# A change to a kernel

A Trainium2 kernel in Tile for eight cores. Each change is traced through the code before it is run; then its result is given, and at the end why.

## The inputs

From the reference program:

~~~python
kernel_name = 'mk_prb_d1_jaxref_r8_7717f1'
~~~

The reference program's inputs, by name, type and shape, before any split over the cores:

~~~text
L0_attn_hidden_states: bfloat16 [2, 512, 256]
L0_attn_q_w: bfloat16 [256, 2048]
L0_attn_k_w: bfloat16 [256, 2048]
L0_attn_v_w: bfloat16 [256, 2048]
L0_attn_q_conv_w: bfloat16 [2048, 4]
L0_attn_k_conv_w: bfloat16 [2048, 4]
L0_attn_v_conv_w: bfloat16 [2048, 4]
L0_attn_f_w1: bfloat16 [256, 128]
L0_attn_f_w2: bfloat16 [128, 2048]
L0_attn_b_w: bfloat16 [256, 16]
L0_attn_A_log: bfloat16 [16]
L0_attn_dt_bias: bfloat16 [2048]
L0_attn_g_w1: bfloat16 [256, 128]
L0_attn_g_w2: bfloat16 [128, 2048]
L0_attn_g_b2: bfloat16 [2048]
L0_attn_o_norm_w: bfloat16 [128]
L0_attn_o_w: bfloat16 [2048, 256]
L0_ffn_SU_ug: bfloat16 [256]
L0_ffn_SU_dp: bfloat16 [1024]
L0_ffn_Wscale_ug: bfloat16 [2048]
L0_ffn_Wscale_dp: bfloat16 [256]
L0_ffn_W_up: bfloat16 [1024, 256]
L0_ffn_W_gate: bfloat16 [1024, 256]
L0_ffn_W_down: bfloat16 [256, 1024]
~~~

## The kernel

This version passes the check below.

~~~python
import contextlib
import numpy as np
import ml_dtypes
from concourse import mybir
import concourse.bass as bass
F32 = mybir.dt.float32
BF = mybir.dt.bfloat16
U16 = mybir.dt.uint16
ACT = mybir.ActivationFunctionType
ALU = mybir.AluOpType
GRP = ("core_b", "hbm")
P = 128
def input_shard_spec():
    col = (None, GRP)
    row = (GRP, None)
    a = "L0_attn_"
    f = "L0_ffn_"
    return {
        a + "hidden_states": ("core_a", None, None),
        a + "q_w": col, a + "k_w": col, a + "v_w": col,
        a + "q_conv_w": row, a + "k_conv_w": row, a + "v_conv_w": row,
        a + "f_w2": col, a + "g_w2": col, a + "b_w": col,
        a + "A_log": (GRP,), a + "dt_bias": (GRP,), a + "g_b2": (GRP,),
        a + "o_w": row,
        f + "SU_dp": (GRP,), f + "W_up": row, f + "W_gate": row,
    }
def _hadamard(n):
    h = np.ones((1, 1))
    while h.shape[0] < n:
        h = np.block([[h, h], [h, -h]])
    return h
def _consts():
    t = np.arange(P)
    segs = []
    for l in range(7):
        b = 1 << l
        up = (t // b) % 2 == 1
        ref = t // (2 * b) * 2 * b + b - 1
        m = np.zeros((P, P))
        for i in range(P):
            if up[i]:
                m[ref[i] + 1:i + 1, i] = 1
            elif l:
                m[i + 1:ref[i] + 1, i] = 1
            else:
                m[i, i] = 1
        segs.append(m)
    segs.append(np.triu(np.ones((P, P))))
    segs.append(np.tril(np.ones((P, P)), -1))
    seg = np.concatenate(segs, 1)
    r, c = t[:, None] % 32, np.arange(32)[None]
    masks = []
    for l in range(5):
        b = 1 << l
        masks.append((r // (2 * b) == c // (2 * b)) & ((r // b) % 2 == 1) & ((c // b) % 2 == 0))
    am = np.concatenate(masks, 1)
    pm = np.concatenate([(r // (2 << l) == c // (2 << l)) & ((c >> l) % 2 == 1) & ((r >> l) % 2 == 0) for l in range(5)] + [r == c], 1)
    eye32 = (r == c)
    had = _hadamard(256).reshape(2, P, 256).transpose(1, 0, 2).reshape(P, 512)
    main = np.concatenate([np.eye(P), eye32, am, had, np.eye(P) * 0.25], 1).astype(ml_dtypes.bfloat16)
    return main, seg.astype(ml_dtypes.bfloat16), pm.astype(np.uint16), np.repeat(_hadamard(4), P, 0).astype(np.float32)
def kernel(tc, ins, outs):
    nc = tc.nc
    A = {k[len("L0_attn_"):]: v for k, v in ins.items() if k.startswith("L0_attn_")}
    Fn = {k[len("L0_ffn_"):]: v for k, v in ins.items() if k.startswith("L0_ffn_")}
    out = outs[0]
    c_main, c_seg, c_pm, c_sgn = _consts()
    d_main = nc.inline_tensor(c_main, name="c_main")
    d_seg = nc.inline_tensor(c_seg, name="c_seg")
    d_pm = nc.inline_tensor(c_pm, name="c_pm")
    d_sgn = nc.inline_tensor(c_sgn, name="c_sgn")
    V, S, G, T = nc.vector, nc.scalar, nc.gpsimd, nc.tensor
    with tc.sbuf_pool(name="one", bufs=1) as one, tc.sbuf_pool(name="rot", bufs=2) as rot, \
            tc.sbuf_pool(name="ebuf", bufs=12) as ebuf, tc.sbuf_pool(name="kbuf", bufs=4) as kbuf, \
            tc.psum_pool(name="pe", bufs=2) as ppe, tc.psum_pool(name="plv", bufs=2) as plv, \
            tc.psum_pool(name="pmm", bufs=2) as pmm, tc.psum_pool(name="pblk", bufs=2) as pblk:
        share = {"base": "wd", "ev1": "diak", "ev2": "diaq", "ev3": "diav", "kq610": "wk", "kq611": "wq", "kq612": "wv", "kq613": "wup",
                 "et61": "prek"}
        def sb(name, shape, dt=BF):
            return one.tile(shape, dt, name=name, tag=share.get(name, name))
        def ptile(kind, shape=(P, 512), dt=F32, name="ps"):
            pool, tag = {"ep": (ppe, "ep"), "lv": (plv, "lv"), "mm": (pmm, "mm"), "blk": (pblk, "blk")}[kind]
            return pool.tile(list(shape), dt, name=name, tag=tag)
        def bc(ap, shape):
            return ap.broadcast_to(shape)
        def flat(ap):
            return ap.rearrange("p a b -> p (a b)")
        groups = {}
        def act(group, **kw):
            i = S.activation(**kw)
            groups.setdefault(group, []).append(getattr(i, "ins", i))
            return i
        def behind(*names):
            st = contextlib.ExitStack()
            for n in names:
                for i in groups.get(n, []):
                    st.enter_context(tc.issue_after(i))
            return st
        pl = S.preload_act_table_set("sqrt_and_others")
        groups["pls"] = [getattr(pl, "ins", pl)]
        x = sb("x", [P, 4, 256])
        xv = A["hidden_states"][0].rearrange("(t p) d -> p t d", p=P)
        nc.sync.dma_start(out=x[:, 0:2], in_=xv[:, 0:2])
        nc.sync.dma_start(out=x[:, 2:4], in_=xv[:, 2:4])
        cm = sb("cm", [P, c_main.shape[1]])
        nc.sync.dma_start(out=cm[:], in_=d_main[:, :])
        ident, eye32 = cm[:, 0:128], cm[:, 128:160]
        amask = cm[:, 160:320].rearrange("p (l j) -> p l j", l=5)
        had = cm[:, 320:832].rearrange("p (k d) -> p k d", k=2)
        identq = cm[:, 832:960]
        wup = sb("wup", [P, 2, 2, 256])
        nc.sync.dma_start(out=wup[:, 0], in_=Fn["W_up"].rearrange("(t p) d -> p t d", p=P))
        nc.sync.dma_start(out=wup[:, 1], in_=Fn["W_gate"].rearrange("(t p) d -> p t d", p=P))
        cw, W = {}, {}
        def load_w(n):
            W[n] = sb("w" + n, [P, 2, 512])
            nc.sync.dma_start(out=W[n][:], in_=A[n + "_w"].rearrange("(k p) n -> p k n", p=P))
        def load_cw(n):
            cw[n] = sb("cw" + n, [P, 4, 4])
            nc.sync.dma_start(out=cw[n][:], in_=A[n + "_conv_w"].rearrange("(h p) t -> p h t", p=P))
        fw1 = sb("fw1", [P, 2, 128])
        nc.sync.dma_start(out=fw1[:], in_=A["f_w1"].rearrange("(k p) n -> p k n", p=P))
        load_cw("k")
        load_w("k")
        fw2 = sb("fw2", [P, 512])
        nc.sync.dma_start(out=fw2[:], in_=A["f_w2"][:, :])
        dtb = sb("dtb", [1, 512])
        nc.sync.dma_start(out=dtb[:], in_=A["dt_bias"][:].rearrange("(o n) -> o n", o=1))
        load_cw("q")
        load_w("q")
        seg = sb("seg", [P, 9, 128])
        nc.sync.dma_start(out=seg[:], in_=d_seg[:, :].rearrange("p (l t) -> p l t", l=9))
        pm = sb("pm", [P, 6, 32], U16)
        nc.sync.dma_start(out=pm[:], in_=d_pm[:, :].rearrange("p (l j) -> p l j", l=6))
        load_cw("v")
        load_w("v")
        pid = nc.sync.partition_id()
        s_idx = pid % 4
        wsc = sb("wsc", [P, 2, 2])
        for ug in range(2):
            nc.sync.dma_start(out=wsc[:, ug], in_=Fn["Wscale_ug"][bass.ds(s_idx * 256 + ug * 1024, 256)].rearrange("(t p) -> p t", p=P))
        sgn = sb("sgn", [P, 4], F32)
        nc.sync.dma_start(out=sgn[:], in_=d_sgn[bass.ds(s_idx * 128, 128), :])
        wd = sb("wd", [P, 2, 1024])
        nc.sync.dma_start(out=wd[:], in_=Fn["W_down"].rearrange("(t p) i -> p t i", p=P))
        ow = sb("ow", [P, 4, 256])
        nc.sync.dma_start(out=ow[:], in_=A["o_w"].rearrange("(h p) d -> p h d", p=P))
        epsln = sb("epsln", [P, 1], F32)
        G.memset(epsln[:], 1e-5)
        su = sb("su", [P, 2])
        G.dma_start(out=su[:], in_=Fn["SU_ug"][:].rearrange("(k p) -> p k", p=P))
        onesr = sb("onesr", [1, P])
        G.memset(onesr[:], 1.0)
        pre = {n: sb(f"pre{n}", [P, 4, 516]) for n in "kqv"}
        for n in "kqv":
            G.memset(pre[n][:, :, 0:3], 0.0)
        ones = sb("ones", [P, 1])
        G.memset(ones[:], 1.0)
        alog = sb("alog", [P, 4])
        G.dma_start(out=alog[:], in_=A["A_log"][:].rearrange("(o n) -> o n", o=1).broadcast_to([P, 4]))
        bw = sb("bw", [P, 2, 4])
        G.dma_start(out=bw[:], in_=A["b_w"].rearrange("(k p) n -> p k n", p=P))
        gw1 = sb("gw1", [P, 2, 128])
        G.dma_start(out=gw1[:], in_=A["g_w1"].rearrange("(k p) n -> p k n", p=P))
        gw2 = sb("gw2", [P, 512])
        G.dma_start(out=gw2[:], in_=A["g_w2"][:, :])
        gb2 = sb("gb2", [P, 4])
        G.dma_start(out=gb2[:], in_=A["g_b2"][:].rearrange("(h p) -> p h", p=P))
        wdp = sb("wdp", [P, 2])
        G.dma_start(out=wdp[:], in_=Fn["Wscale_dp"][:].rearrange("(k p) -> p k", p=P))
        sudp = sb("sudp", [P, 2])
        G.dma_start(out=sudp[:], in_=Fn["SU_dp"][:].rearrange("(k p) -> p k", p=P))
        onw = sb("onw", [P, 1])
        G.dma_start(out=onw[:], in_=A["o_norm_w"][:].rearrange("(p o) -> p o", o=1))
        phalf = sb("phalf", [P, 8], F32)
        G.memset(phalf[:], 0.5)
        RB = [sb(f"RB{g}", [P, 8, 128]) for g in range(2)]
        PF = [sb(f"PF{g}", [P, 8, 128]) for g in range(2)]
        T64 = [sb(f"T64{g}", [64, 8, 64]) for g in range(2)]
        Pc = [sb(f"Pc{g}", [P, 8, 32]) for g in range(2)]
        for g in range(2):
            G.memset(Pc[g][:], 0.0)
            G.memset(RB[g][:], 0.0)
            G.memset(T64[g][:], 0.0)
            G.memset(PF[g][:], 0.0)
        xnT = sb("xnT", [P, 2, 512])
        st = sb("st", [P, 4, 6], F32)
        mv = sb("mv", [P, 4, 2], F32)
        rstd = sb("rstd", [P, 4], F32)
        xn = sb("xn", [P, 4, 256])
        for t in range(4):
            V.bn_stats(out=st[:, t], in_=x[:, t])
            V.bn_aggr(out=mv[:, t], in_=st[:, t])
        with behind("pls"):
            act("sqrt", out=rstd[:], in_=mv[:, :, 1], func=ACT.Sqrt, bias=epsln[:, 0:1])
        V.reciprocal(out=rstd[:], in_=rstd[:])
        for t in range(4):
            V.tensor_scalar(out=xn[:, t], in0=x[:, t], scalar1=mv[:, t, 0:1], scalar2=rstd[:, t:t + 1], op0=ALU.subtract, op1=ALU.mult)
        for k in range(2):
            tp = ptile("mm", dt=BF)
            for t in range(4):
                T.transpose(tp[:, t * 128:t * 128 + 128], xn[:, t, k * 128:k * 128 + 128], ident)
            if k:
                S.activation(out=xnT[:, k], in_=tp[:], func=ACT.Copy)
            else:
                V.tensor_copy(xnT[:, k], tp[:])
        wT = sb("wT", [P, 2, 2, 256])
        for ug in range(2):
            tp = ptile("blk", dt=BF)
            for k in range(2):
                for t in range(2):
                    T.transpose(tp[:, k * 256 + t * 128:k * 256 + t * 128 + 128], wup[:, ug, t, k * 128:k * 128 + 128], ident)
            S.activation(out=wT[:, :, ug], in_=tp[:].rearrange("p (k i) -> p k i", k=2), func=ACT.Copy)
        wp = sb("wp", [P, 2, 512])
        suh = sb("suh", [P, 2], F32)
        V.tensor_scalar(out=suh[:], in0=su[:], scalar1=1.0 / 16, scalar2=None, op0=ALU.mult)
        for m in range(2):
            ps = ptile("blk")
            for k in range(2):
                T.matmul(ps[:], lhsT=had[:, k, m * 128:m * 128 + 128], rhs=wT[:, k].rearrange("p u i -> p (u i)"), start=k == 0, stop=k == 1)
            S.activation(out=wp[:, m], in_=ps[:], func=ACT.Copy, scale=suh[:, m:m + 1])
        h1T = sb("h1T", [P, 512])
        ps = ptile("mm")
        for k in range(2):
            T.matmul(ps[:], lhsT=fw1[:, k], rhs=xnT[:, k], start=k == 0, stop=k == 1)
        V.tensor_copy(h1T[:], ps[:])
        spl = [sb(f"spl{c}", [P, 512]) for c in range(4)]
        with behind("sqrt"):
            for c in range(4):
                ps = ptile("ep" if c < 2 else "lv")
                T.matmul(ps[:], lhsT=h1T[:, c * 128:c * 128 + 128], rhs=fw2[:], start=True, stop=False)
                T.matmul(ps[:], lhsT=onesr[:], rhs=dtb[:], start=False, stop=True)
                act("softplus", out=spl[c][:], in_=ps[:], func=ACT.Softplus)
        dia = {n: sb(f"dia{n}", [P, 4, 4, 128]) for n in "kqv"}
        kT = [[sb(f"kT{g}{h}", [P, 256]) for h in range(4)] for g in range(2)]
        qT = [[sb(f"qT{g}{h}", [P, 256]) for h in range(4)] for g in range(2)]
        def mkdiag(n, h):
            V.tensor_tensor(out=dia[n][:, h], in0=bc(ident.unsqueeze(1), [P, 4, 128]), in1=bc(cw[n][:, h].unsqueeze(2), [P, 4, 128]), op=ALU.mult)
        def proj(n, h, g):
            ps = ptile("blk", (P, 256))
            for k in range(2):
                T.matmul(ps[:], lhsT=W[n][:, k, h * 128:h * 128 + 128], rhs=xnT[:, k, g * 256:g * 256 + 256], start=k == 0, stop=k == 1)
            if g == 0 and n == "k":
                V.tensor_copy(pre[n][:, h, 3 + 256 * g:259 + 256 * g], ps[:])
            else:
                S.activation(out=pre[n][:, h, 3 + 256 * g:259 + 256 * g], in_=ps[:], func=ACT.Copy)
        def conv(n, h, g, group):
            ps = ptile("lv" if g == 0 else "blk", (P, 256))
            for t in range(4):
                T.matmul(ps[:], lhsT=dia[n][:, h, t], rhs=pre[n][:, h, 256 * g + t:256 * g + t + 256], start=t == 0, stop=t == 3)
            dst = (kT if n == "k" else qT)[g][h]
            th = rot.tile([P, 256], BF, name="th", tag="th")
            act(group, out=th[:], in_=ps[:], func=ACT.Tanh, scale=0.5)
            V.scalar_tensor_tensor(out=dst[:], in0=th[:], scalar=1.0, in1=ps[:], op0=ALU.add, op1=ALU.mult)
        jobs = [(n, h) for h in range(4) for n in "kq"]
        def qk(g, group):
            for j in range(len(jobs) + 2):
                if j < len(jobs):
                    if g == 0:
                        mkdiag(*jobs[j])
                    proj(*jobs[j], g)
                if j >= 2:
                    conv(*jobs[j - 2], g, group)
        bet = sb("bet", [P, 16], F32)
        with behind("softplus"):
            qk(0, "siluA")
            ps = ptile("mm", (P, 16))
            for c in range(4):
                for k in range(2):
                    T.matmul(ps[:, c * 4:c * 4 + 4], lhsT=xnT[:, k, c * 128:c * 128 + 128], rhs=bw[:, k], start=k == 0, stop=k == 1)
            act("siluA", out=bet[:], in_=ps[:], func=ACT.Tanh, scale=0.5)
        V.tensor_scalar(out=bet[:], in0=bet[:], scalar1=0.5, scalar2=0.5, op0=ALU.mult, op1=ALU.add)
        nA = sb("nA", [P, 4], F32)
        ssq = [sb(f"ssq{g}", [P, 16], F32) for g in range(2)]
        bp = [sb(f"bp{g}", [P, 8], F32) for g in range(2)]
        nbp = [sb(f"nbp{g}", [P, 8], F32) for g in range(2)]
        irk = [sb(f"irk{g}", [P, 8], F32) for g in range(2)]
        weps = [sb(f"weps{g}", [P, 8], F32) for g in range(2)]
        Mb = [sb(f"Mb{g}", [P, 5, 8, 32]) for g in range(2)]
        def norms(g):
            for j, src, eng in ((0, kT, V), (1, qT, G)):
                ssp = ptile("mm", (P, 8))
                for h in range(4):
                    sq = rot.tile([P, 256], BF, name="sq", tag="sq%d" % j)
                    eng.tensor_tensor(out=sq[:], in0=src[g][h][:], in1=src[g][h][:], op=ALU.mult)
                    for c in range(2):
                        T.matmul(ssp[:, c * 4 + h:c * 4 + h + 1], lhsT=sq[:, c * 128:c * 128 + 128], rhs=ones[:], start=True, stop=True)
                V.tensor_scalar(out=ssq[g][:, j * 8:j * 8 + 8], in0=ssp[:], scalar1=4e-6, scalar2=None, op0=ALU.add)
                if j == 0:
                    V.reciprocal(out=bp[g][:], in_=ssq[g][:, 0:8])
                    V.tensor_tensor(out=bp[g][:], in0=bp[g][:], in1=bet[:, g * 8:g * 8 + 8], op=ALU.mult)
                    for l in range(5):
                        G.tensor_tensor(out=Mb[g][:, l], in0=bc(amask[:, l].unsqueeze(1), [P, 8, 32]), in1=bc(bp[g][:].unsqueeze(2), [P, 8, 32]), op=ALU.mult)
            G.tensor_scalar(out=nbp[g][:], in0=bp[g][:], scalar1=-1.0, scalar2=None, op0=ALU.mult)
            G.tensor_tensor(out=irk[g][:], in0=ssq[g][:, 0:8], in1=phalf[:], op=ALU.pow)
            G.tensor_scalar(out=weps[g][:], in0=ssq[g][:, 8:16], scalar1=1e-5 * 128, scalar2=None, op0=ALU.mult)
        kend = [sb(f"kend{g}", [P, 8, 128]) for g in range(2)]
        KQ6 = {}
        ET6 = {}
        def prep(g):
            exg = f"exp{g}"
            Al = [sb(f"A{g}{l}", [P, 8, 32]) for l in range(5)]
            def decay(h, sl, et):
                n = len(sl)
                ep = ptile("ep", (P, 2, n, 128))
                for c in range(2):
                    T.matmul(ep[:, c].rearrange("p l t -> p (l t)"), lhsT=spl[2 * g + c][:, h * 128:h * 128 + 128], rhs=seg[:, sl[0]:sl[0] + n].rearrange("p l t -> p (l t)"), start=True, stop=True)
                act(exg, out=et if sl[0] == 6 else et[:], in_=ep[:], func=ACT.Exp, scale=nA[:, h:h + 1])
            ET6[g] = sb(f"et6{g}", [P, 4, 2, 2, 128])
            ets = {}
            for sl in ((0, 1), (2, 3), (4, 5), (6, 7)):
                if sl[0] == 4:
                    yield
                for h in range(4):
                    ets[h, sl] = ET6[g][:, h] if sl[0] == 6 else ebuf.tile([P, 2, 2, 128], BF, name="et", tag="et")
                    decay(h, sl, ets[h, sl])
            for h in range(4):
                ets[h] = rot.tile([P, 2, 1, 128], BF, name="ete", tag="ete%d" % h)
                decay(h, (8,), ets[h])
            yield
            def scaled(h, sl):
                et = ets[h, sl]
                kq = kbuf.tile([P, 2, 2, 2, 128], BF, name="kq", tag="kq")
                for j, src in ((0, kT), (1, qT)):
                    s3 = src[g][h][:].rearrange("p (c o t) -> p c o t", c=2, o=1)
                    V.tensor_tensor(out=kq[:, j], in0=et[:], in1=bc(s3, [P, 2, 2, 128]), op=ALU.mult)
                return et, kq
            def take(l, ps):
                V.tensor_tensor(out=Al[l][:], in0=ps[:, :, 0:32], in1=Mb[g][:, l], op=ALU.mult)
                V.copy_predicated(Pc[g][:], bc(pm[:, l].unsqueeze(1), [P, 8, 32]), ps[:, :, 32:64])
            def blk(m):
                return slice(32 * m, 32 * m + 32)
            l0 = ptile("lv", (P, 8, 64))
            l1 = ptile("lv", (P, 8, 64))
            for h in range(4):
                et, kq = scaled(h, (0, 1))
                for c in range(2):
                    u = c * 4 + h
                    for m in range(4):
                        T.matmul(l0[blk(m), u, 0:32], lhsT=kq[:, 0, c, 0, blk(m)], rhs=kT[g][h][:, c * 128 + 32 * m:c * 128 + 32 * m + 32], start=True, stop=True, tile_position=(0, 32 * m))
                    for m in range(4):
                        T.matmul(l0[blk(m), u, 32:64], lhsT=kT[g][h][:, c * 128 + 32 * m:c * 128 + 32 * m + 32], rhs=kq[:, 1, c, 0, blk(m)], start=True, stop=True, tile_position=(0, 32 * m))
                    for m in range(4):
                        T.matmul(l1[blk(m), u], lhsT=kq[:, 0, c, 1, blk(m)], rhs=kq[:, :, c, 1, blk(m)], start=True, stop=True, tile_position=(0, 32 * m))
            take(0, l0)
            take(1, l1)
            def inverse_step(l, Tc, Rc):
                x1 = ptile("mm", (P, 8, 32))
                for u in range(8):
                    for m in range(4):
                        T.matmul(x1[blk(m), u], lhsT=Al[l][blk(m), u], rhs=Rc[blk(m), u], start=True, stop=True, tile_position=(32 * m, 32 * m))
                x1s = rot.tile([P, 8, 32], BF, name="x1s", tag="x1s")
                S.activation(out=x1s[:], in_=x1[:], func=ACT.Copy)
                d = ptile("mm", (P, 8, 32))
                for u in range(8):
                    for m in range(4):
                        T.matmul(d[blk(m), u], lhsT=x1s[blk(m), u], rhs=Tc[blk(m), u], start=True, stop=True, tile_position=(32 * m, 32 * m))
                Tn = sb(f"T{g}{l}", [P, 8, 32])
                V.tensor_tensor(out=Tn[:], in0=Tc[:], in1=d[:], op=ALU.subtract)
                Rn = sb(f"R{g}{l}", [P, 8, 32])
                V.transpose(out=flat(Rn[:]), in_=flat(Tn[:]))
                return Tn, Rn
            Tc = sb(f"T{g}0", [P, 8, 32])
            V.tensor_tensor(out=Tc[:], in0=bc(eye32.unsqueeze(1), [P, 8, 32]), in1=Al[0][:], op=ALU.subtract)
            Rc = sb(f"R{g}0", [P, 8, 32])
            V.transpose(out=flat(Rc[:]), in_=flat(Tc[:]))
            Tc, Rc = inverse_step(1, Tc, Rc)
            yield
            lv = [ptile("lv", (P, 8, 64)) for _ in range(2)]
            for h in range(4):
                et, kq = scaled(h, (2, 3))
                for c in range(2):
                    for i in range(2):
                        for m in range(4):
                            T.matmul(lv[i][blk(m), c * 4 + h], lhsT=kq[:, 0, c, i, blk(m)], rhs=kq[:, :, c, i, blk(m)], start=True, stop=True, tile_position=(0, 32 * m))
            for i in range(2):
                take(2 + i, lv[i])
                Tc, Rc = inverse_step(2 + i, Tc, Rc)
            yield
            l4 = ptile("lv", (P, 8, 64))
            l5 = ptile("lv", (P, 2, 8, 32))
            for h in range(4):
                et, kq = scaled(h, (4, 5))
                for c in range(2):
                    u = c * 4 + h
                    for m in range(4):
                        T.matmul(l4[blk(m), u], lhsT=kq[:, 0, c, 0, blk(m)], rhs=kq[:, :, c, 0, blk(m)], start=True, stop=True, tile_position=(0, 32 * m))
                    for p in range(2):
                        lo, hi = slice(64 * p, 64 * p + 32), slice(64 * p + 32, 64 * p + 64)
                        T.matmul(l5[lo, 0, u], lhsT=kq[:, 0, c, 1, lo], rhs=kq[:, 1, c, 1, hi], start=True, stop=True, tile_position=(0, 64 * p))
                        T.matmul(l5[hi, 0, u], lhsT=kq[:, 0, c, 1, hi], rhs=kq[:, 0, c, 1, lo], start=True, stop=True, tile_position=(0, 64 * p + 32))
                    for m in range(4):
                        tk = slice(c * 128 + 32 * m, c * 128 + 32 * m + 32)
                        T.matmul(l5[blk(m), 1, u], lhsT=kT[g][h][:, tk], rhs=qT[g][h][:, tk], start=True, stop=True, tile_position=(0, 32 * m))
            take(4, l4)
            Tc, Rc = inverse_step(4, Tc, Rc)
            A5 = sb(f"A5{g}", [P, 8, 32])
            V.tensor_copy(A5[:], l5[:, 0])
            V.copy_predicated(Pc[g][:], bc(pm[:, 5].unsqueeze(1), [P, 8, 32]), l5[:, 1])
            yield
            l6 = ptile("lv", (P, 8, 64))
            for h in range(4):
                et = ets[h, (6, 7)]
                KQ6[g, h] = kq = sb(f"kq6{g}{h}", [P, 2, 2, 2, 128])
                k3 = kT[g][h][:].rearrange("p (c o t) -> p c o t", c=2, o=1)
                q3 = qT[g][h][:].rearrange("p (c t) -> p c t", c=2)
                V.tensor_tensor(out=kq[:, 0], in0=et, in1=bc(k3, [P, 2, 2, 128]), op=ALU.mult)
                V.tensor_tensor(out=kq[:, 1, :, 0, 64:128], in0=et[:, :, 0, 64:128], in1=q3[:, :, 64:128], op=ALU.mult)
                G.tensor_tensor(out=kq[:, 1, :, 1], in0=et[:, :, 1], in1=q3, op=ALU.mult)
                for c in range(2):
                    u = c * 4 + h
                    T.matmul(l6[64:128, u], lhsT=kq[:, 0, c, 0, 64:128], rhs=kq[:, 0, c, 0, 0:64], start=True, stop=True, tile_position=(0, 64))
                    T.matmul(l6[0:64, u], lhsT=kq[:, 0, c, 0, 0:64], rhs=kq[:, 1, c, 0, 64:128], start=True, stop=True, tile_position=(0, 0))
            Rb = sb(f"Rb{g}", [P, 8, 32])
            V.tensor_tensor(out=Rb[:], in0=Rc[:], in1=bc(bp[g][:].unsqueeze(2), [P, 8, 32]), op=ALU.mult)
            x5 = ptile("mm", (P, 8, 32))
            for u in range(8):
                for p in range(2):
                    lo, hi = slice(64 * p, 64 * p + 32), slice(64 * p + 32, 64 * p + 64)
                    T.matmul(x5[lo, u], lhsT=A5[hi, u], rhs=Rb[hi, u], start=True, stop=True, tile_position=(64 * p + 32, 64 * p))
                    T.matmul(x5[hi, u], lhsT=A5[hi, u], rhs=Rb[hi, u], start=True, stop=True, tile_position=(64 * p + 32, 64 * p + 32))
            x5s = rot.tile([P, 8, 32], BF, name="x1s", tag="x1s")
            S.activation(out=x5s[:], in_=x5[:], func=ACT.Copy)
            for m in (2, 3, 0, 1):
                (V if m > 1 else G).tensor_copy(RB[g][blk(m), :, blk(m)], Rb[blk(m)])
            for m in range(2):
                S.activation(out=T64[g][blk(m), :, blk(m)], in_=Tc[blk(m)], func=ACT.Copy)
            d5 = ptile("mm", (P, 8, 32))
            for u in range(8):
                for p in range(2):
                    lo, hi = slice(64 * p, 64 * p + 32), slice(64 * p + 32, 64 * p + 64)
                    T.matmul(d5[lo, u], lhsT=Tc[lo, u], rhs=x5s[lo, u], start=True, stop=True, tile_position=(64 * p, 64 * p))
                    T.matmul(d5[hi, u], lhsT=x5s[lo, u], rhs=Tc[lo, u], start=True, stop=True, tile_position=(64 * p, 64 * p + 32))
            A6 = sb(f"A6{g}", [P, 8, 64])
            V.tensor_copy(A6[64:128], l6[64:128])
            for p in (1, 0):
                lo, hi = slice(64 * p, 64 * p + 32), slice(64 * p + 32, 64 * p + 64)
                V.tensor_tensor(out=RB[g][lo, :, hi], in0=d5[lo], in1=bc(nbp[g][lo].unsqueeze(2), [32, 8, 32]), op=ALU.mult)
            S.activation(out=T64[g][32:64, :, 0:32], in_=d5[32:64], func=ACT.Copy, scale=-1.0)
            x6 = ptile("lv", (P, 8, 64))
            for u in range(8):
                T.matmul(x6[0:64, u], lhsT=A6[64:128, u], rhs=RB[g][64:128, u, 64:128], start=True, stop=True, tile_position=(64, 0))
            x6s = sb(f"x6s{g}", [64, 8, 64])
            S.activation(out=x6s[:], in_=x6[0:64], func=ACT.Copy)
            d6 = ptile("lv", (P, 8, 64))
            for u in range(8):
                T.matmul(d6[0:64, u], lhsT=T64[g][0:64, u], rhs=x6s[:, u], start=True, stop=True, tile_position=(0, 0))
            V.tensor_tensor(out=RB[g][0:64, :, 64:128], in0=d6[0:64], in1=bc(nbp[g][0:64].unsqueeze(2), [64, 8, 64]), op=ALU.mult)
            S.activation(out=PF[g][0:64, :, 64:128], in_=l6[0:64], func=ACT.Copy)
            for m in range(4):
                G.tensor_copy(PF[g][blk(m), :, blk(m)], Pc[g][blk(m)])
            for p in range(2):
                lo, hi = slice(64 * p, 64 * p + 32), slice(64 * p + 32, 64 * p + 64)
                G.tensor_copy(PF[g][lo, :, hi], A5[lo])
            ke = []
            for h in range(4):
                et = ets[h]
                k_ = rot.tile([P, 2, 128], BF, name="ke", tag="ke%d" % h)
                G.tensor_tensor(out=k_[:], in0=et[:, :, 0], in1=kT[g][h][:].rearrange("p (c t) -> p c t", c=2), op=ALU.mult)
                ke.append(k_)
            for c in range(2):
                tp = ptile("mm", (P, 4, 128), BF)
                for h in range(4):
                    T.transpose(tp[:, h], ke[h][:, c], ident)
                S.activation(out=kend[g][:, c * 4:c * 4 + 4], in_=tp[:], func=ACT.Copy)
            yield
        norms(0)
        with behind("softplus"):
            act("nA", out=nA[:], in_=alog[:], func=ACT.Exp)
            V.tensor_scalar(out=nA[:], in0=nA[:], scalar1=-1.0, scalar2=None, op0=ALU.mult)
        p0 = prep(0)
        with behind("softplus"):
            next(p0)
            qk(1, "half1")
            next(p0)
            for _ in range(4):
                next(p0)
            norms(1)
            p1 = prep(1)
            next(p1)
            next(p1)
        wscf = sb("wscf", [P, 2, 2], F32)
        G.tensor_copy(wscf[:], wsc[:])
        hgb = sb("hgb", [P, 4], F32)
        G.tensor_scalar(out=hgb[:], in0=gb2[:], scalar1=0.5, scalar2=None, op0=ALU.mult)
        vv = [sb(f"vv{c}", [P, 512]) for c in range(4)]
        vp = [sb(f"vp{c}", [P, 4, 128]) for c in range(4)]
        gat = sb("gat", [P, 4, 512])
        gmT = sb("gmT", [P, 512])
        hT = sb("hT", [P, 2, 512])
        for h in range(4):
            mkdiag("v", h)
        def vconv(c):
            ps = ptile("blk")
            for h in range(4):
                for t in range(4):
                    T.matmul(ps[:, h * 128:h * 128 + 128], lhsT=pre["v"][:, h, c * 128 + t:c * 128 + t + 128], rhs=dia["v"][:, h, t], start=t == 0, stop=t == 3)
            act("siluB", out=vv[c][:], in_=ps[:], func=ACT.Silu)
            g, cc = c // 2, c % 2
            G.tensor_tensor(out=vp[c][:], in0=vv[c][:].rearrange("p (h v) -> p h v", h=4), in1=bc(irk[g][:, cc * 4:cc * 4 + 4].unsqueeze(2), [P, 4, 128]), op=ALU.mult)
        for g in range(2):
            for h in range(4):
                proj("v", h, g)
        ps = ptile("blk")
        for k in range(2):
            T.matmul(ps[:], lhsT=gw1[:, k], rhs=xnT[:, k], start=k == 0, stop=k == 1)
        S.activation(out=gmT[:], in_=ps[:], func=ACT.Copy)
        with behind("softplus"):
            for h in range(4):
                ps = ptile("blk")
                T.matmul(ps[:], lhsT=gw2[:, h * 128:h * 128 + 128], rhs=gmT[:], start=True, stop=True)
                act("siluB", out=gat[:, h], in_=ps[:], func=ACT.Tanh, scale=0.5, bias=hgb[:, h:h + 1])
        with behind("softplus"):
            next(p1)
        with behind("exp0", "exp1", "nA", "siluA", "half1"):
            for c in range(4):
                vconv(c)
            for t in range(2):
                sg = rot.tile([P, 512], BF, name="sg", tag="sg")
                ps = ptile("blk")
                for m in range(2):
                    T.matmul(ps[:], lhsT=wp[:, m, 256 + t * 128:256 + t * 128 + 128], rhs=xnT[:, m], start=m == 0, stop=m == 1)
                act("siluB", out=sg[:], in_=ps[:], func=ACT.Silu, scale=wscf[:, 1, t:t + 1])
                ps = ptile("blk")
                for m in range(2):
                    T.matmul(ps[:], lhsT=wp[:, m, t * 128:t * 128 + 128], rhs=xnT[:, m], start=m == 0, stop=m == 1)
                V.scalar_tensor_tensor(out=hT[:, t], in0=ps[:], scalar=wscf[:, 0, t:t + 1], in1=sg[:], op0=ALU.mult, op1=ALU.mult)
        with behind("siluB"):
            pl = S.preload_act_table_set("natural_log_exp_and_others")
            groups["pl1"] = [getattr(pl, "ins", pl)]
        state = [None]
        us = {}
        rs = {0: (vp[0], None)}
        def scan_res(c):
            g, cc = c // 2, c % 2
            Sb = state[0]
            r = rot.tile([P, 4, 128], BF, name="r", tag="r")
            rs[c] = r, Sb
            if c < 3:
                dd[c] = sb(f"dd{c}", [P, 4, 128])
                G.tensor_tensor(out=dd[c][:], in0=bc(ident.unsqueeze(1), [P, 4, 128]), in1=bc(ET6[g][:, :, cc, 1, 127:128], [P, 4, 128]), op=ALU.mult)
            ps = ptile("mm")
            for h in range(4):
                T.matmul(ps[:, h * 128:h * 128 + 128], lhsT=KQ6[g, h][:, 0, cc, 1], rhs=Sb[:, h], start=True, stop=True)
            V.tensor_tensor(out=r[:], in0=vp[c][:], in1=ps[:].rearrange("p (h v) -> p h v", h=4), op=ALU.subtract)
        dd = {}
        def scan_state(c):
            g, cc = c // 2, c % 2
            r, Sb = rs[c]
            ps = ptile("mm")
            for h in range(4):
                T.matmul(ps[:, h * 128:h * 128 + 128], lhsT=RB[g][:, cc * 4 + h], rhs=r[:, h], start=True, stop=True)
            u = sb(f"u{c}", [P, 4, 128])
            S.activation(out=flat(u[:]), in_=ps[:], func=ACT.Copy)
            us[c] = u, Sb
            if c < 3:
                ps = ptile("mm")
                for h in range(4):
                    if c:
                        T.matmul(ps[:, h * 128:h * 128 + 128], lhsT=dd[c][:, h], rhs=Sb[:, h], start=True, stop=False)
                    T.matmul(ps[:, h * 128:h * 128 + 128], lhsT=kend[g][:, cc * 4 + h], rhs=u[:, h], start=c == 0, stop=True)
                Sn = sb(f"S{c}", [P, 4, 128])
                S.activation(out=flat(Sn[:]), in_=ps[:], func=ACT.Copy)
                state[0] = Sn
        ev = [sb(f"ev{c}", [P, 8, 256]) for c in range(4)]
        base = sb("base", [P, 4, 256], F32)
        def scan_out(c):
            g, cc = c // 2, c % 2
            u, Sb = us[c]
            po = ptile("blk", (P, 4, 128))
            for h in range(4):
                if c:
                    T.matmul(po[:, h], lhsT=Sb[:, h], rhs=KQ6[g, h][:, 1, cc, 1], start=True, stop=False)
                T.matmul(po[:, h], lhsT=u[:, h], rhs=PF[g][:, cc * 4 + h], start=c == 0, stop=True)
            sq = rot.tile([P, 4, 128], BF, name="osq", tag="osq")
            S.activation(out=flat(sq[:]), in_=flat(po[:]), func=ACT.Square)
            og = rot.tile([P, 4, 128], BF, name="og", tag="og")
            V.scalar_tensor_tensor(out=og[:], in0=gat[:, :, c * 128:c * 128 + 128], scalar=1.0, in1=po[:], op0=ALU.add, op1=ALU.mult)
            pn = ptile("mm", (P, 4))
            for h in range(4):
                T.matmul(pn[:, h:h + 1], lhsT=sq[:, h], rhs=ones[:], start=True, stop=True)
            fac = rot.tile([P, 4], F32, name="fac", tag="fac")
            V.scalar_tensor_tensor(out=fac[:], in0=pn[:], scalar=1.0 / 128, in1=weps[g][:, cc * 4:cc * 4 + 4], op0=ALU.mult, op1=ALU.add)
            S.activation(out=fac[:], in_=fac[:], func=ACT.Ln)
            S.activation(out=fac[:], in_=fac[:], func=ACT.Exp, scale=-0.5)
            y = sb(f"y{c}", [P, 256])
            acc = base[:, c]
            for hh in range(2):
                py = ptile("blk", (P, 2, 256))
                for i in range(2):
                    h = 2 * hh + i
                    T.matmul(py[:, i], lhsT=og[:, h], rhs=owp[:, h], start=True, stop=True)
                for i in range(2):
                    h = 2 * hh + i
                    nx = y if h == 3 else rot.tile([P, 256], F32, name="acc", tag="acc")
                    V.scalar_tensor_tensor(out=nx[:], in0=py[:, i], scalar=fac[:, h:h + 1], in1=acc, op0=ALU.mult, op1=ALU.add)
                    acc = nx[:]
            with tc.collective(replica_groups=[list(range(8))], shared_outs=[ev[c][:]], sems=1) as cc_:
                (recv,) = cc_.sems
                cc_.remote_dma_broadcast_einops(ev[c][:], y[:], remote_sem=recv, repeat="R p f -> S p R f")
                cc_.wait_inc(recv, 16, acquire=[ev[c][:]])
        def final(c):
            for b in range(2):
                ps = ptile("lv", (P, 256))
                for r in range(4):
                    T.matmul(ps[:], lhsT=ident, rhs=ev[c][:, b * 4 + r], start=r == 0, stop=r == 3)
                fo = rot.tile([P, 256], BF, name="fo", tag="fo%d" % b)
                if b:
                    V.tensor_copy(fo[:], ps[:])
                else:
                    S.activation(out=fo[:], in_=ps[:], func=ACT.Copy)
                (nc.sync if b else S).dma_start(out=out[b, c * 128:c * 128 + 128, :], in_=fo[:])
        def late(fn, *a):
            with behind("siluB", "pl1"):
                return fn(*a)
        scan_state(0)
        swd = sb("swd", [P, 4, 2], F32)
        G.tensor_tensor(out=swd[:], in0=bc(sgn[:].unsqueeze(2), [P, 4, 2]), in1=bc(wdp[:].unsqueeze(1), [P, 4, 2]), op=ALU.mult)
        dg = sb("dg", [P, 4, 2, 128])
        for s in range(4):
            G.tensor_tensor(out=dg[:, s], in0=bc(ident.unsqueeze(1), [P, 2, 128]), in1=bc(swd[:, s].unsqueeze(2), [P, 2, 128]), op=ALU.mult)
        ps = ptile("blk")
        for a in range(2):
            for o in range(2):
                j = a * 256 + o * 128
                for s in range(4):
                    T.matmul(ps[:, j:j + 128], lhsT=wd[:, o, s * 256 + a * 128:s * 256 + a * 128 + 128], rhs=dg[:, s, o], start=s == 0, stop=s == 3)
        vT = sb("vT", [P, 2, 256])
        S.activation(out=flat(vT[:]), in_=ps[:], func=ACT.Copy)
        ps = ptile("blk")
        for m in range(2):
            for a in range(2):
                T.matmul(ps[:, m * 256:m * 256 + 256], lhsT=had[:, a, m * 128:m * 128 + 128], rhs=vT[:, a], start=a == 0, stop=a == 1)
        gd = sb("gd", [P, 2, 256])
        sudh = sb("sudh", [P, 2], F32)
        V.tensor_scalar(out=sudh[:], in0=sudp[:], scalar1=1.0 / 32, scalar2=None, op0=ALU.mult)
        for m in range(2):
            V.tensor_scalar(out=gd[:, m], in0=ps[:, m * 256:m * 256 + 256], scalar1=sudh[:, m:m + 1], scalar2=None, op0=ALU.mult)
        owp = sb("owp", [P, 4, 256])
        onwf = sb("onwf", [P, 1], F32)
        V.tensor_scalar(out=onwf[:], in0=onw[:], scalar1=0.5, scalar2=None, op0=ALU.mult)
        V.tensor_scalar(out=owp[:].rearrange("p h d -> p (h d)"), in0=ow[:].rearrange("p h d -> p (h d)"), scalar1=onwf[:, 0:1], scalar2=None, op0=ALU.mult)
        for c in range(4):
            py = ptile("blk", (P, 256))
            for t in range(2):
                T.matmul(py[:], lhsT=hT[:, t, c * 128:c * 128 + 128], rhs=gd[:, t], start=t == 0, stop=False)
            T.matmul(py[:], lhsT=identq, rhs=x[:, c], start=False, stop=True)
            S.activation(out=base[:, c], in_=py[:], func=ACT.Copy)
        scan_res(1)
        late(next, p1)
        scan_state(1)
        late(next, p1)
        late(scan_out, 0)
        late(next, p1)
        scan_res(2)
        late(scan_out, 1)
        late(next, p1, None)
        scan_state(2)
        scan_res(3)
        scan_state(3)
        late(scan_out, 2)
        late(scan_out, 3)
        for c in range(4):
            final(c)
~~~

## The check

Each version is built for the chip and then run in the instruction-level simulator with its race detector on. The run must end, and the outputs must be finite and agree with the reference within bounds. A version can fail by a data race, a semaphore race, a deadlock, NaN or inf, wrong values, a read of memory that it has not written, or a refusal by the build. The simulator fills memory that was never written with NaN and refuses most reads of bytes that still belong to an earlier tile. Tile gives a tile its slot at its first write; tiles of one tag take their slots in the order in which the code first writes them, while other ready work may be reordered; a deadlock over slots is found when the kernel is built.

## Change 1, to the kernel above

~~~diff
--- before.py
+++ after.py
@@ -172,8 +172,6 @@
         G.dma_start(out=sudp[:], in_=Fn["SU_dp"][:].rearrange("(k p) -> p k", p=P))
         onw = sb("onw", [P, 1])
         G.dma_start(out=onw[:], in_=A["o_norm_w"][:].rearrange("(p o) -> p o", o=1))
-        phalf = sb("phalf", [P, 8], F32)
-        G.memset(phalf[:], 0.5)
         RB = [sb(f"RB{g}", [P, 8, 128]) for g in range(2)]
         PF = [sb(f"PF{g}", [P, 8, 128]) for g in range(2)]
         T64 = [sb(f"T64{g}", [64, 8, 64]) for g in range(2)]
@@ -211,14 +209,6 @@
                 for t in range(2):
                     T.transpose(tp[:, k * 256 + t * 128:k * 256 + t * 128 + 128], wup[:, ug, t, k * 128:k * 128 + 128], ident)
             S.activation(out=wT[:, :, ug], in_=tp[:].rearrange("p (k i) -> p k i", k=2), func=ACT.Copy)
-        wp = sb("wp", [P, 2, 512])
-        suh = sb("suh", [P, 2], F32)
-        V.tensor_scalar(out=suh[:], in0=su[:], scalar1=1.0 / 16, scalar2=None, op0=ALU.mult)
-        for m in range(2):
-            ps = ptile("blk")
-            for k in range(2):
-                T.matmul(ps[:], lhsT=had[:, k, m * 128:m * 128 + 128], rhs=wT[:, k].rearrange("p u i -> p (u i)"), start=k == 0, stop=k == 1)
-            S.activation(out=wp[:, m], in_=ps[:], func=ACT.Copy, scale=suh[:, m:m + 1])
         h1T = sb("h1T", [P, 512])
         ps = ptile("mm")
         for k in range(2):
@@ -271,6 +261,14 @@
             act("siluA", out=bet[:], in_=ps[:], func=ACT.Tanh, scale=0.5)
         V.tensor_scalar(out=bet[:], in0=bet[:], scalar1=0.5, scalar2=0.5, op0=ALU.mult, op1=ALU.add)
         nA = sb("nA", [P, 4], F32)
+        wp = sb("wp", [P, 2, 512])
+        suh = sb("suh", [P, 2], F32)
+        V.tensor_scalar(out=suh[:], in0=su[:], scalar1=1.0 / 16, scalar2=None, op0=ALU.mult)
+        for m in range(2):
+            ps = ptile("blk")
+            for k in range(2):
+                T.matmul(ps[:], lhsT=had[:, k, m * 128:m * 128 + 128], rhs=wT[:, k].rearrange("p u i -> p (u i)"), start=k == 0, stop=k == 1)
+            S.activation(out=wp[:, m], in_=ps[:], func=ACT.Copy, scale=suh[:, m:m + 1])
         ssq = [sb(f"ssq{g}", [P, 16], F32) for g in range(2)]
         bp = [sb(f"bp{g}", [P, 8], F32) for g in range(2)]
         nbp = [sb(f"nbp{g}", [P, 8], F32) for g in range(2)]
@@ -292,10 +290,11 @@
                     for l in range(5):
                         G.tensor_tensor(out=Mb[g][:, l], in0=bc(amask[:, l].unsqueeze(1), [P, 8, 32]), in1=bc(bp[g][:].unsqueeze(2), [P, 8, 32]), op=ALU.mult)
             G.tensor_scalar(out=nbp[g][:], in0=bp[g][:], scalar1=-1.0, scalar2=None, op0=ALU.mult)
-            G.tensor_tensor(out=irk[g][:], in0=ssq[g][:, 0:8], in1=phalf[:], op=ALU.pow)
+            G.tensor_scalar(out=irk[g][:], in0=ssq[g][:, 0:8], scalar1=0.25, scalar2=0.5, op0=ALU.mult, op1=ALU.pow)
             G.tensor_scalar(out=weps[g][:], in0=ssq[g][:, 8:16], scalar1=1e-5 * 128, scalar2=None, op0=ALU.mult)
         kend = [sb(f"kend{g}", [P, 8, 128]) for g in range(2)]
         KQ6 = {}
+        KE = {}
         ET6 = {}
         def prep(g):
             exg = f"exp{g}"
@@ -411,6 +410,19 @@
                     u = c * 4 + h
                     T.matmul(l6[64:128, u], lhsT=kq[:, 0, c, 0, 64:128], rhs=kq[:, 0, c, 0, 0:64], start=True, stop=True, tile_position=(0, 64))
                     T.matmul(l6[0:64, u], lhsT=kq[:, 0, c, 0, 0:64], rhs=kq[:, 1, c, 0, 64:128], start=True, stop=True, tile_position=(0, 0))
+            ke = []
+            for h in range(4):
+                et = ets[h]
+                k_ = sb(f"ke{g}{h}", [P, 2, 128])
+                G.tensor_tensor(out=k_[:], in0=et[:, :, 0], in1=kT[g][h][:].rearrange("p (c t) -> p c t", c=2), op=ALU.mult)
+                ke.append(k_)
+            for c in range(2):
+                tp = ptile("mm", (P, 4, 128), BF)
+                for h in range(4):
+                    T.transpose(tp[:, h], ke[h][:, c], ident)
+                S.activation(out=kend[g][:, c * 4:c * 4 + 4], in_=tp[:], func=ACT.Copy)
+            KE[g] = ke
+            yield
             Rb = sb(f"Rb{g}", [P, 8, 32])
             V.tensor_tensor(out=Rb[:], in0=Rc[:], in1=bc(bp[g][:].unsqueeze(2), [P, 8, 32]), op=ALU.mult)
             x5 = ptile("mm", (P, 8, 32))
@@ -437,12 +449,12 @@
                 lo, hi = slice(64 * p, 64 * p + 32), slice(64 * p + 32, 64 * p + 64)
                 V.tensor_tensor(out=RB[g][lo, :, hi], in0=d5[lo], in1=bc(nbp[g][lo].unsqueeze(2), [32, 8, 32]), op=ALU.mult)
             S.activation(out=T64[g][32:64, :, 0:32], in_=d5[32:64], func=ACT.Copy, scale=-1.0)
-            x6 = ptile("lv", (P, 8, 64))
+            x6 = ptile("mm", (P, 8, 64))
             for u in range(8):
                 T.matmul(x6[0:64, u], lhsT=A6[64:128, u], rhs=RB[g][64:128, u, 64:128], start=True, stop=True, tile_position=(64, 0))
             x6s = sb(f"x6s{g}", [64, 8, 64])
             S.activation(out=x6s[:], in_=x6[0:64], func=ACT.Copy)
-            d6 = ptile("lv", (P, 8, 64))
+            d6 = ptile("mm", (P, 8, 64))
             for u in range(8):
                 T.matmul(d6[0:64, u], lhsT=T64[g][0:64, u], rhs=x6s[:, u], start=True, stop=True, tile_position=(0, 0))
             V.tensor_tensor(out=RB[g][0:64, :, 64:128], in0=d6[0:64], in1=bc(nbp[g][0:64].unsqueeze(2), [64, 8, 64]), op=ALU.mult)
@@ -452,17 +464,6 @@
             for p in range(2):
                 lo, hi = slice(64 * p, 64 * p + 32), slice(64 * p + 32, 64 * p + 64)
                 G.tensor_copy(PF[g][lo, :, hi], A5[lo])
-            ke = []
-            for h in range(4):
-                et = ets[h]
-                k_ = rot.tile([P, 2, 128], BF, name="ke", tag="ke%d" % h)
-                G.tensor_tensor(out=k_[:], in0=et[:, :, 0], in1=kT[g][h][:].rearrange("p (c t) -> p c t", c=2), op=ALU.mult)
-                ke.append(k_)
-            for c in range(2):
-                tp = ptile("mm", (P, 4, 128), BF)
-                for h in range(4):
-                    T.transpose(tp[:, h], ke[h][:, c], ident)
-                S.activation(out=kend[g][:, c * 4:c * 4 + 4], in_=tp[:], func=ACT.Copy)
             yield
         norms(0)
         with behind("softplus"):
@@ -473,7 +474,7 @@
             next(p0)
             qk(1, "half1")
             next(p0)
-            for _ in range(4):
+            for _ in range(5):
                 next(p0)
             norms(1)
             p1 = prep(1)
@@ -481,9 +482,12 @@
             next(p1)
         wscf = sb("wscf", [P, 2, 2], F32)
         G.tensor_copy(wscf[:], wsc[:])
+        wsch = sb("wsch", [P, 2], F32)
+        G.tensor_scalar(out=wsch[:], in0=wscf[:, 1], scalar1=0.5, scalar2=None, op0=ALU.mult)
+        wscu = sb("wscu", [P, 2], F32)
+        G.tensor_tensor(out=wscu[:], in0=wscf[:, 0], in1=wsch[:], op=ALU.mult)
         hgb = sb("hgb", [P, 4], F32)
         G.tensor_scalar(out=hgb[:], in0=gb2[:], scalar1=0.5, scalar2=None, op0=ALU.mult)
-        vv = [sb(f"vv{c}", [P, 512]) for c in range(4)]
         vp = [sb(f"vp{c}", [P, 4, 128]) for c in range(4)]
         gat = sb("gat", [P, 4, 512])
         gmT = sb("gmT", [P, 512])
@@ -495,9 +499,12 @@
             for h in range(4):
                 for t in range(4):
                     T.matmul(ps[:, h * 128:h * 128 + 128], lhsT=pre["v"][:, h, c * 128 + t:c * 128 + t + 128], rhs=dia["v"][:, h, t], start=t == 0, stop=t == 3)
-            act("siluB", out=vv[c][:], in_=ps[:], func=ACT.Silu)
+            th = rot.tile([P, 512], BF, name="thv", tag="thv")
+            act("tanh", out=th[:], in_=ps[:], func=ACT.Tanh, scale=0.5)
+            v2 = rot.tile([P, 512], BF, name="v2", tag="v2")
+            V.scalar_tensor_tensor(out=v2[:], in0=th[:], scalar=1.0, in1=ps[:], op0=ALU.add, op1=ALU.mult)
             g, cc = c // 2, c % 2
-            G.tensor_tensor(out=vp[c][:], in0=vv[c][:].rearrange("p (h v) -> p h v", h=4), in1=bc(irk[g][:, cc * 4:cc * 4 + 4].unsqueeze(2), [P, 4, 128]), op=ALU.mult)
+            G.tensor_tensor(out=vp[c][:], in0=v2[:].rearrange("p (h v) -> p h v", h=4), in1=bc(irk[g][:, cc * 4:cc * 4 + 4].unsqueeze(2), [P, 4, 128]), op=ALU.mult)
         for g in range(2):
             for h in range(4):
                 proj("v", h, g)
@@ -509,23 +516,30 @@
             for h in range(4):
                 ps = ptile("blk")
                 T.matmul(ps[:], lhsT=gw2[:, h * 128:h * 128 + 128], rhs=gmT[:], start=True, stop=True)
-                act("siluB", out=gat[:, h], in_=ps[:], func=ACT.Tanh, scale=0.5, bias=hgb[:, h:h + 1])
+                act("tanh", out=gat[:, h], in_=ps[:], func=ACT.Tanh, scale=0.5, bias=hgb[:, h:h + 1])
         with behind("softplus"):
             next(p1)
-        with behind("exp0", "exp1", "nA", "siluA", "half1"):
-            for c in range(4):
+        with behind("softplus"):
+            for c in range(2):
                 vconv(c)
+        def ffn_up():
             for t in range(2):
                 sg = rot.tile([P, 512], BF, name="sg", tag="sg")
+                th = rot.tile([P, 512], BF, name="thv", tag="thv")
                 ps = ptile("blk")
                 for m in range(2):
                     T.matmul(ps[:], lhsT=wp[:, m, 256 + t * 128:256 + t * 128 + 128], rhs=xnT[:, m], start=m == 0, stop=m == 1)
-                act("siluB", out=sg[:], in_=ps[:], func=ACT.Silu, scale=wscf[:, 1, t:t + 1])
+                act("tanh", out=th[:], in_=ps[:], func=ACT.Tanh, scale=wsch[:, t:t + 1])
+                V.scalar_tensor_tensor(out=sg[:], in0=th[:], scalar=1.0, in1=ps[:], op0=ALU.add, op1=ALU.mult)
                 ps = ptile("blk")
                 for m in range(2):
                     T.matmul(ps[:], lhsT=wp[:, m, t * 128:t * 128 + 128], rhs=xnT[:, m], start=m == 0, stop=m == 1)
-                V.scalar_tensor_tensor(out=hT[:, t], in0=ps[:], scalar=wscf[:, 0, t:t + 1], in1=sg[:], op0=ALU.mult, op1=ALU.mult)
-        with behind("siluB"):
+                V.scalar_tensor_tensor(out=hT[:, t], in0=ps[:], scalar=wscu[:, t:t + 1], in1=sg[:], op0=ALU.mult, op1=ALU.mult)
+        with behind("softplus"):
+            ffn_up()
+            for c in range(2, 4):
+                vconv(c)
+        with behind("tanh", "siluA", "half1"):
             pl = S.preload_act_table_set("natural_log_exp_and_others")
             groups["pl1"] = [getattr(pl, "ins", pl)]
         state = [None]
@@ -562,6 +576,38 @@
                 Sn = sb(f"S{c}", [P, 4, 128])
                 S.activation(out=flat(Sn[:]), in_=ps[:], func=ACT.Copy)
                 state[0] = Sn
+        pair = {}
+        def pair_left():
+            ps = ptile("blk")
+            for h in range(4):
+                T.matmul(ps[:, h * 128:h * 128 + 128], lhsT=KQ6[1, h][:, 0, 1, 1], rhs=KE[1][h][:, 0], start=True, stop=True)
+            gs = sb("gs", [P, 4, 128])
+            S.activation(out=flat(gs[:]), in_=ps[:], func=ACT.Copy)
+            kd = sb("kd", [P, 4, 128])
+            for h in range(4):
+                G.tensor_scalar(out=kd[:, h], in0=KQ6[1, h][:, 0, 1, 1], scalar1=ET6[1][:, h, 0, 1, 127:128], scalar2=None, op0=ALU.mult)
+            pair["g"], pair["kd"] = gs, kd
+        def pair_res():
+            Sb = state[0]
+            ps = ptile("blk")
+            for h in range(4):
+                T.matmul(ps[:, h * 128:h * 128 + 128], lhsT=pair["kd"][:, h], rhs=Sb[:, h], start=True, stop=True)
+            r = sb("r3", [P, 4, 128])
+            V.tensor_tensor(out=r[:], in0=vp[3][:], in1=ps[:].rearrange("p (h v) -> p h v", h=4), op=ALU.subtract)
+            pair["r"] = r
+        def pair_state():
+            ps = ptile("lv")
+            for h in range(4):
+                T.matmul(ps[:, h * 128:h * 128 + 128], lhsT=pair["g"][:, h], rhs=RB[1][:, 4 + h], start=True, stop=True)
+            mt = sb("mt", [P, 4, 128])
+            V.tensor_scalar(out=flat(mt[:]), in0=ps[:], scalar1=-1.0, scalar2=None, op0=ALU.mult)
+            ps = ptile("lv")
+            for h in range(4):
+                T.matmul(ps[:, h * 128:h * 128 + 128], lhsT=RB[1][:, 4 + h], rhs=pair["r"][:, h], start=True, stop=False)
+                T.matmul(ps[:, h * 128:h * 128 + 128], lhsT=mt[:, h], rhs=us[2][0][:, h], start=False, stop=True)
+            u = sb("u3", [P, 4, 128])
+            S.activation(out=flat(u[:]), in_=ps[:], func=ACT.Copy)
+            us[3] = u, state[0]
         ev = [sb(f"ev{c}", [P, 8, 256]) for c in range(4)]
         base = sb("base", [P, 4, 256], F32)
         def scan_out(c):
@@ -586,7 +632,7 @@
             y = sb(f"y{c}", [P, 256])
             acc = base[:, c]
             for hh in range(2):
-                py = ptile("blk", (P, 2, 256))
+                py = ptile("ep", (P, 2, 256))
                 for i in range(2):
                     h = 2 * hh + i
                     T.matmul(py[:, i], lhsT=og[:, h], rhs=owp[:, h], start=True, stop=True)
@@ -611,7 +657,7 @@
                     S.activation(out=fo[:], in_=ps[:], func=ACT.Copy)
                 (nc.sync if b else S).dma_start(out=out[b, c * 128:c * 128 + 128, :], in_=fo[:])
         def late(fn, *a):
-            with behind("siluB", "pl1"):
+            with behind("pl1"):
                 return fn(*a)
         scan_state(0)
         swd = sb("swd", [P, 4, 2], F32)
@@ -647,17 +693,18 @@
             T.matmul(py[:], lhsT=identq, rhs=x[:, c], start=False, stop=True)
             S.activation(out=base[:, c], in_=py[:], func=ACT.Copy)
         scan_res(1)
-        late(next, p1)
+        next(p1)
         scan_state(1)
-        late(next, p1)
+        next(p1)
         late(scan_out, 0)
-        late(next, p1)
+        pair_left()
+        next(p1)
         scan_res(2)
+        pair_res()
         late(scan_out, 1)
-        late(next, p1, None)
+        next(p1, None)
         scan_state(2)
-        scan_res(3)
-        scan_state(3)
+        pair_state()
         late(scan_out, 2)
         late(scan_out, 3)
         for c in range(4):
~~~

### Trace

1. Inventory, in diff order.
   - `phalf` goes. `irk` becomes `0.25` mult then `0.5` pow on G.
   - The `wp`/`suh` block (tag "blk") moves below `bet`.
   - `KE = {}` is added. In `prep`, the `ke`/`kend` block moves to just after `l6`, uses persistent tiles `ke{g}{h}`, sets `KE[g] = ke`, and is followed by a new `yield`.
   - `x6` and `d6` go from "lv" to "mm".
   - p0's loop grows from `range(4)` to `range(5)`.
   - `wsch`, `wscu` are added and `vv` goes; `vconv` and the FFN use Tanh with tags "thv" and "v2"; the act group is renamed "tanh".
   - The preload is now behind "tanh", "siluA", "half1".
   - `pair_left`, `pair_res`, `pair_state` are added (tiles gs, kd, r3, mt, u3; banks "blk" and "lv").
   - `py` goes to "ep". `late` keeps only "pl1".
   - In the final sequence the `p1` calls lose `late`, `pair_left()` and `pair_res()` are inserted, and `scan_res(3)`/`scan_state(3)` are replaced.

2. `irk`. The old value is ssq^0.5; the new one is (0.25·ssq)^0.5 = 0.5·sqrt(ssq). `v2 = (tanh(x/2)+1)·x` is 2·silu(x), so `vp = v2·irk` equals the old silu·sqrt(ssq). The two halves cancel.

3. FFN. With s1 = `wscf[:, 1]` and `wsch = 0.5·s1`, `sg = (1+tanh(s1·x/2))·x`. The old silu(s1·x) is 0.5·s1·x·(1+tanh(s1·x/2)), so the missing factor is 0.5·s1 = `wsch`. `wscu = s0·wsch` supplies it. `wscf` is written by `G.tensor_copy` before both reads, and Tile orders the accesses.

4. `wp` move. `wT`, `had` and `su` are written earlier; `wp` is first read in `ffn_up`, which is traced later. Each "blk" tile is evacuated within its own iteration, so slot rotation over 2 buffers proceeds.

5. Generator `prep`: yields counted by hand in the new text.
   - Y1: `if sl[0] == 4: yield`.
   - Y2: after the `(8,)` decays.
   - Y3: after `inverse_step(1, Tc, Rc)`.
   - Y4: after levels 2 and 3.
   - Y5: after `V.copy_predicated(Pc[g][:], ..., l5[:, 1])`.
   - Y6 (new): after `KE[g] = ke`.
   - Y7: the end.
   The old text has six, and old p0 made 1 + 1 + 4 = 6 calls, which agrees. New p0 makes 1 + 1 + 5 = 7, so `RB[0]`, `PF[0]` and `kend[0]` are complete before `scan_state(0)`.

6. p1 run by hand.
   - Call 1 and call 2: the two `next(p1)` after `p1 = prep(1)`. p1 stands at Y2.
   - Call 3: `with behind("softplus"): next(p1)` after the gate loop. It stands at Y3, with `inverse_step(1)` done.
   - `ffn_up` and `vconv` do not advance it.
   - After `scan_res(1)`, call 4: Y4. After `scan_state(1)`, call 5: Y5, with l4 and l5 done.
   - `late(scan_out, 0)` uses only g = 0 entries: `KQ6[0, h]` and `PF[0]`.
   - `pair_left()` comes next, with p1 standing at Y5.
   - Only then come call 6 (to Y6), `scan_res(2)`, `pair_res`, `scan_out(1)`, and call 7 (to Y7).

7. What does `pair_left` need at that point? Its first matmul is `lhsT=KQ6[1, h][:, 0, 1, 1], rhs=KE[1][h][:, 0]`. The only writer of `KQ6[1, h]` is `KQ6[g, h] = kq = sb(f"kq6{g}{h}", ...)`, in the l6 loop, which lies between Y5 and Y6. The only writer of `KE[1]` is `KE[g] = ke`, also between Y5 and Y6. Neither has executed. `KQ6` holds only keys (0,0) to (0,3), and `KE` holds only key 0.

8. Could the call be deferred? `pair_left()` is a plain function called directly, not a generator, and `KQ6` is an ordinary dictionary created by `KQ6 = {}`. The lookup `KQ6[1, 0]` at h = 0 happens while the kernel is being traced, so Python raises a KeyError. No scheduler reordering can help, since no tile handle exists to attach a dependence to. `ET6[1]` does exist, set during call 1, but that is not the failing name.

9. Recheck of the count. If one more call preceded `pair_left`, p1 would stand at Y6 and the names would exist. Calls in the printed text are 2 + 1 + 2 before it, five in all, then two after, seven in total. Seven matches the seven yields, with `RB[1]` finished at call 7 just before `scan_state(2)`. No hidden call remains.

10. Remaining places, briefly: algebra. `kd` scales the chunk 3 keys by the chunk 2 decay, and `pair_res` reads `state[0]` = S1, giving vp3 − kdᵀS1. `gs` is [t3, s2], and `mt = −gsᵀ·RB`. The second matmul then adds −RBᵀ·gs·u2. The sum equals the old RBᵀ·(vp3 − kᵀS2). `us[3]` pairs u3 with S2, as before. The values would be right if the names existed.

11. Remaining places: PSUM. `x6` and `d6` in "mm" follow x5 and d5, each read before its tag's second successor is written. `py` in "ep" is [P, 2, 256] F32, 2 KiB, one bank. In `pair_state` the first "lv" tile is evacuated into `mt` before the second group reads it. Nothing stands out here. G reads only SBUF in the added instructions (`kd`, `wsch`, `wscu`), so no Pool operand lies in PSUM.

12. Weighing. The single decisive fault is the lookup of `KQ6[1, 0]` in `pair_left` one generator step too early. It is certain and independent of schedule, and it is met during construction, before anything could be simulated. It is expected to show as a kernel that cannot be built, so the build category is forecast.

Verdict before the run: the build refuses it (chance of passing: 3 in 100).

### Result

The version was refused by the build.

~~~text
AssertionError: tensor_scalar on nc.gpsimd: op0=mult and op1=pow must each be one of bypass, add, subtract, mult, max, min, is_equal, is_gt, is_ge, is_le, is_lt, the Pool engine's TENSOR_SCALAR op set (neuron-cc: NCC_IXCG966 "Instruction engine check failed (Pool)"; a bit-vector op pair is a Vector-engine-only form there, NCC_IBIR766). not_equal and the bit-vector ops run on nc.vector.tensor_scalar; divide, pow, mod and abs_max on neither engine's tensor_scalar
~~~

## Trying a fix

The message rejects a `tensor_scalar` on `nc.gpsimd` with `op0=mult`, `op1=pow`. Only the changed `irk` line has that pair; it runs in `norms(0)`, before either generator. `pow` is in neither engine's `tensor_scalar`, so moving the line to V would not help. The repair must supply 0.5·sqrt(ssq): scale on Pool, then the `tensor_tensor` power with `phalf` that built before.

Two later places also need mending. Steps 7 and 8 hold: `pair_left()` reads `KQ6[1, 0]` after five p1 calls, but the sixth creates it. By the printed shapes, padded to 32 bytes, the change raises SBUF from 209088 to 213216 bytes per partition, above the Trainium skill's 208 KiB (page "SBUF — State Buffer"). The `spl` tiles are dead by then and fit `gs`, `kd`, `r3`, `mt`.

~~~diff
--- before.py
+++ after.py
@@ -76,5 +76,5 @@
             tc.psum_pool(name="pmm", bufs=2) as pmm, tc.psum_pool(name="pblk", bufs=2) as pblk:
         share = {"base": "wd", "ev1": "diak", "ev2": "diaq", "ev3": "diav", "kq610": "wk", "kq611": "wq", "kq612": "wv", "kq613": "wup",
-                 "et61": "prek"}
+                "et61": "prek", "gs": "spl0", "kd": "spl1", "r3": "spl2", "mt": "spl3"}
         def sb(name, shape, dt=BF):
             return one.tile(shape, dt, name=name, tag=share.get(name, name))
@@ -173,4 +173,6 @@
         onw = sb("onw", [P, 1])
         G.dma_start(out=onw[:], in_=A["o_norm_w"][:].rearrange("(p o) -> p o", o=1))
+        phalf = sb("phalf", [P, 8], F32)
+        G.memset(phalf[:], 0.5)
         RB = [sb(f"RB{g}", [P, 8, 128]) for g in range(2)]
         PF = [sb(f"PF{g}", [P, 8, 128]) for g in range(2)]
@@ -291,5 +293,6 @@
                         G.tensor_tensor(out=Mb[g][:, l], in0=bc(amask[:, l].unsqueeze(1), [P, 8, 32]), in1=bc(bp[g][:].unsqueeze(2), [P, 8, 32]), op=ALU.mult)
             G.tensor_scalar(out=nbp[g][:], in0=bp[g][:], scalar1=-1.0, scalar2=None, op0=ALU.mult)
-            G.tensor_scalar(out=irk[g][:], in0=ssq[g][:, 0:8], scalar1=0.25, scalar2=0.5, op0=ALU.mult, op1=ALU.pow)
+            G.tensor_scalar(out=irk[g][:], in0=ssq[g][:, 0:8], scalar1=0.25, scalar2=None, op0=ALU.mult)
+            G.tensor_tensor(out=irk[g][:], in0=irk[g][:], in1=phalf[:], op=ALU.pow)
             G.tensor_scalar(out=weps[g][:], in0=ssq[g][:, 8:16], scalar1=1e-5 * 128, scalar2=None, op0=ALU.mult)
         kend = [sb(f"kend{g}", [P, 8, 128]) for g in range(2)]
@@ -698,6 +701,6 @@
         next(p1)
         late(scan_out, 0)
+        next(p1)
         pair_left()
-        next(p1)
         scan_res(2)
         pair_res()
~~~

The power returns to a form that built, and its 0.25 keeps the halves cancelling. `pair_left()` now follows the sixth call, so both dictionaries hold its keys. Sharing brings SBUF to 209152 bytes; every `spl` read is traced before the new first writes, so no slot cycle is seen. The main remaining risk is the bf16 pointer scalar in `kd` on Pool, which the first refusal may have hidden. Success is more likely than not. Chance of passing: 75 in 100.

The patched version passed the check.

The run confirms that the scale and the `tensor_tensor` power build, and that the whole patch passes the check; nothing was run on a chip. The patch cures the fault. It gives up folding `irk` into one instruction, the removal of `phalf`, and the earlier place of `pair_left()`. Neither the swapped call nor the shared `spl` tags were tested alone, so the SBUF count is not proven as a fault.

## Why change 1 failed

The rule comes from the message: on Pool, legality is judged per instruction, and each op of a `tensor_scalar` must belong to that instruction's own set, whatever the other op is. Before the change the power stood in a `tensor_tensor` with a tile of exponents, a form that the passing kernel had already built.

On a chip. The build refuses this version, so no program exists and nothing reaches a chip.

The trace in hindsight. The forecast was right. It reached a build refusal by another cause: the trace blamed `pair_left`, while the build stopped earlier, at `norms(0)`.

Step 2 recomputed the value of `irk` and never tested the op pair. Step 11 lists "the added instructions (`kd`, `wsch`, `wscu`)" and leaves out the changed `irk` instruction, the one refused.

Step 12 is false where it says "The single decisive fault is the lookup of `KQ6[1, 0]`" and that this lookup is met during construction. The `pow` in `norms` is met first, and the build never reaches the lookup.

Steps 5, 7, 8 and 9 hold: there are seven yields, and five `p1` calls come before `pair_left()`. By the code that lookup is a second fault, but the first refusal hid it, so no run showed it. In the patched version `next(p1)` precedes `pair_left()`. Step 6 errs in one detail that does not touch this count: at c = 0 the `if c:` in `scan_out` skips the matmul on `KQ6`, so `late(scan_out, 0)` reads `PF[0]` but not `KQ6[0, h]`.

The trace never counts the SBUF that the new tiles take. The patched version lets `gs`, `kd`, `r3` and `mt` reuse the `spl` slots, and the runs do not show whether the failing version would have fitted.

To carry over. When a change puts an op into a `tensor_scalar` on the Pool engine, check each op against that instruction's allowed set, since neither equal arithmetic nor the same op in a `tensor_tensor` makes the form legal. Take the refusals in the order in which the kernel body is traced.
